# A change to a kernel

A Trainium2 kernel in Tile for eight cores. Each change is traced through the code before it is run; then its result is given, and at the end why.

## The inputs

From the reference program:

~~~python
kernel_name = 'mk_recurrent_d1_jaxref_r8_341a5f'
_drawn_inputs = setup_float32
def setup_float32(seed: int=0):
    np.random.seed(seed)
    _w = jnp.asarray
    def _L0_attn_setup():
        import jax, jax.numpy as jnp
        import numpy as np
        import math
        B, S, DM = (1, 256, 512)
        H, HKV, HD = (32, 8, 128)
        EPS = 1e-06
        NEG_INF = -1e+30
        def _alibi_slopes(n_heads: int) -> np.ndarray:
            start = 2 ** (-2 ** (-(math.log2(n_heads) - 3)))
            return np.array([start * start ** i for i in range(n_heads)], dtype=np.float32)
        def _rmsnorm(t, w):
            tf = t.astype(jnp.float32)
            inv = jax.lax.rsqrt(jnp.mean(tf * tf, axis=-1, keepdims=True) + EPS)
            return (tf * inv * w).astype(t.dtype)
        key = jax.random.key(0)
        ks = jax.random.split(key, 5)
        std = 0.02
        return {'x': jax.random.normal(ks[0], (B, S, DM), dtype=jnp.float32), 'Wq': jax.random.normal(ks[1], (H * HD, DM), dtype=jnp.float32) * std, 'Wk': jax.random.normal(ks[2], (HKV * HD, DM), dtype=jnp.float32) * std, 'Wv': jax.random.normal(ks[3], (HKV * HD, DM), dtype=jnp.float32) * std, 'Wo': jax.random.normal(ks[4], (H * HD, DM), dtype=jnp.float32).T * (std / math.sqrt(2 * 32)), 'q_norm_w': jnp.ones((HD,), dtype=jnp.float32), 'k_norm_w': jnp.ones((HD,), dtype=jnp.float32)}
    _L0_attn_in = _L0_attn_setup()
    def _L0_ffn_setup():
        import jax, jax.numpy as jnp
        import numpy as np
        B, S, H, I = (4, 256, 512, 1376)
        key = jax.random.key(0)
        k0, k1, k2, k3 = jax.random.split(key, 4)
        scale = 0.02
        return {'x': jax.random.normal(k0, (B, S, H), dtype=jnp.float32), 'w_gate': jax.random.normal(k1, (I, H), dtype=jnp.float32) * scale, 'w_up': jax.random.normal(k2, (I, H), dtype=jnp.float32) * scale, 'w_down': jax.random.normal(k3, (H, I), dtype=jnp.float32) * scale}
    _L0_ffn_in = _L0_ffn_setup()
    _d = {'L0_attn_x': _L0_attn_in['x'], 'L0_attn_Wq': _L0_attn_in['Wq'], 'L0_attn_Wk': _L0_attn_in['Wk'], 'L0_attn_Wv': _L0_attn_in['Wv'], 'L0_attn_Wo': _L0_attn_in['Wo'], 'L0_attn_q_norm_w': _L0_attn_in['q_norm_w'], 'L0_attn_k_norm_w': _L0_attn_in['k_norm_w'], 'L0_ffn_w_gate': _L0_ffn_in['w_gate'], 'L0_ffn_w_up': _L0_ffn_in['w_up'], 'L0_ffn_w_down': _L0_ffn_in['w_down']}
    _x0 = _d['L0_attn_x']
    _d['L0_attn_x'] = jax.random.normal(jax.random.fold_in(jax.random.key(0), 1), (2, 1024, 512), dtype=_x0.dtype)
    del _x0
    return _d
def setup_float32(seed=0):
    import zlib
    import numpy as np
    out = dict(_drawn_inputs(seed))
    spreads = {'L0_attn_q_norm_w': (1.0, 0.6), 'L0_attn_k_norm_w': (1.0, 0.6)}
    factors = {'L0_attn_Wq': 8.0,
     'L0_attn_Wk': 8.0,
     'L0_attn_Wv': 8.0,
     'L0_attn_Wo': 8.0,
     'L0_ffn_w_gate': 8.0,
     'L0_ffn_w_up': 8.0,
     'L0_ffn_w_down': 8.0}
    for name, (base, spread) in spreads.items():
        noise = np.random.default_rng([zlib.crc32(name.encode()), seed]).standard_normal(out[name].shape)
        drawn = base * np.exp(spread * noise) if base else spread * noise
        out[name] = jnp.asarray(drawn.astype(out[name].dtype))
    for name, factor in factors.items():
        out[name] = (out[name] * factor).astype(out[name].dtype)
    return out
def setup_inputs():
    return {k: jnp.asarray(v).astype(jnp.bfloat16) for k, v in setup_float32(0).items()}
~~~

## The kernel

This version passes the check below.

~~~python
import math
from contextlib import ExitStack
import numpy as np
import concourse.bass as bass
from concourse import mybir
from concourse.kernels.custom_comms.mesh import tile_mesh_allgather_device, tile_mesh_einops_device
F = mybir.ActivationFunctionType
A = mybir.AluOpType
X8 = ("core_a", "core_b", "hbm")
G8 = [list(range(8))]
SHIFT = 32.0
S, DM, H, HKV, HD, I = 1024, 512, 32, 8, 128, 1376
AC = [(0, 0, 4), (0, 4, 4), (1, 4, 4), (1, 0, 4)]
CH = [(0, 0, 0, 4, 0), (1, 0, 4, 4, 64), (2, 1, 4, 4, 0), (3, 1, 0, 2, 64), (3, 1, 2, 2, 96)]
def input_shard_spec():
    return {
        "L0_attn_Wq": (X8, None),
        "L0_attn_Wk": (X8, None),
        "L0_attn_Wv": (X8, None),
        "L0_attn_Wo": (None, X8),
    }
def _slopes():
    start = 2 ** (-(2 ** (-(math.log2(H) - 3))))
    s = np.array([start * start**i for i in range(H)], dtype=np.float32)
    return np.ascontiguousarray(s.reshape(8, 4)).astype(np.float32)
def kernel(tc, ins, outs):
    nc = tc.nc
    bf, f32, i32 = mybir.dt.bfloat16, mybir.dt.float32, mybir.dt.int32
    x, out = ins["L0_attn_x"], outs[0]
    pid = nc.gpsimd.partition_id()
    slopes_d = nc.inline_tensor(_slopes())
    with (
        tc.sbuf_pool(name="const", bufs=1) as cp,
        tc.sbuf_pool(name="work", bufs=2) as wp,
        tc.psum_pool(name="ps", bufs=2) as ps,
        tc.manual_schedule(engines={mybir.EngineType.SP, mybir.EngineType.Pool}),
        ExitStack() as early,
    ):
        xf = x.rearrange("b s d -> (b s) d")
        of = out.rearrange("b s d -> (b s) d")
        ep = early.enter_context(tc.sbuf_pool(name="early", bufs=1))
        wqkv = ep.tile([128, 4, 768], bf, name="wqkv")
        xT = [ep.tile([128, 4, 1024], bf, name=f"xT{b}") for b in range(2)]
        xt = ep.tile([128, 8, 512], bf, name="xt")
        xo = cp.tile([64, len(CH), 512], bf, name="xo")
        xo2 = cp.tile([128, 2, 512], bf, name="xo2")
        slo = cp.tile([128, 4], f32, name="slo")
        qkn = cp.tile([128, 2], bf, name="qkn")
        def load_xT(b, half):
            nc.sync.dma_start_transpose(out=xT[b][:, :, half * 512 : half * 512 + 512], in_=x[b][half * 512 : half * 512 + 512, :])
        nc.sync.dma_start_transpose(out=wqkv[:, :, 0:512], in_=ins["L0_attn_Wq"][:, :])
        nc.sync.dma_start_transpose(out=wqkv[:, :, 512:640], in_=ins["L0_attn_Wk"][:, :])
        nc.sync.dma_start_transpose(out=wqkv[:, :, 640:768], in_=ins["L0_attn_Wv"][:, :])
        load_xT(0, 0)
        xv = xf.rearrange("(t p) d -> p t d", p=128)
        nc.sync.dma_start(out=xt[:, 0:4], in_=xv[:, 0:4])
        load_xT(0, 1)
        nc.sync.dma_start(out=xt[:, 4:8], in_=xv[:, 4:8])
        load_xT(1, 0)
        nc.scalar.dma_start(out=qkn[:, 0:1], in_=ins["L0_attn_q_norm_w"].rearrange("(p o) -> p o", o=1))
        nc.scalar.dma_start(out=qkn[:, 1:2], in_=ins["L0_attn_k_norm_w"].rearrange("(p o) -> p o", o=1))
        slo1 = cp.tile([1, 4], f32, name="slo1")
        nc.gpsimd.dma_start(out=slo1[:], in_=slopes_d[bass.ds(pid, 1), :])
        cpl = cp.tile([128, 1], f32, name="cpl")
        nc.vector.memset(cpl[:], SHIFT)
        ones = cp.tile([128, 128], bf, name="ones")
        nc.vector.memset(ones[:], 1.0 / 512)
        u = ep.tile([128, 1024], f32, name="u")
        nc.gpsimd.iota(u[:], pattern=[[-1, 1024]], base=0, channel_multiplier=1, allow_small_or_imprecise_dtypes=True)
        nc.gpsimd.affine_select(out=u[:], in_=u[:], pattern=[[1, 1024]], compare_op=A.is_ge, fill=-1e30, base=0, channel_multiplier=-1)
        idn = cp.tile([128, 128], bf, name="idn")
        nc.gpsimd.memset(idn[:], 0.0)
        nc.gpsimd.affine_select(out=idn[:], in_=idn[:], pattern=[[-1, 128]], compare_op=A.not_equal, fill=1.0, base=0, channel_multiplier=1)
        vx = [cp.tile([128, 8, 129], bf, name=f"vx{b}") for b in range(2)]
        for b in range(2):
            nc.gpsimd.memset(vx[b][:, :, 128:129], 1.0)
        qkw = cp.tile([128, 1], f32, name="qkw")
        nc.vector.tensor_tensor(out=qkw[:], in0=qkn[:, 0:1], in1=qkn[:, 1:2], op=A.mult)
        onef = cp.tile([1, 128], f32, name="onef")
        nc.vector.memset(onef[:], 1.0)
        wc = ep.tile([128, 4, 768], bf, name="wc")
        wm = ep.tile([128, 768], bf, name="wm")
        psl = ps.tile([128, 4], f32, name="psl", tag="o")
        def means():
            nc.tensor.matmul(psl[:], lhsT=onef[:], rhs=slo1[:], start=True, stop=True)
            nc.vector.tensor_copy(slo[:], psl[:])
            for c0, c1 in ((0, 512), (512, 768)):
                pm = ps.tile([128, 512], f32, name="pm", tag="m")
                for k in range(4):
                    nc.tensor.matmul(pm[:, 0 : c1 - c0], lhsT=ones[:], rhs=wqkv[:, k, c0:c1], start=k == 0, stop=k == 3)
                nc.vector.tensor_copy(wm[:, c0:c1], pm[:, 0 : c1 - c0])
                for k in range(4):
                    nc.vector.tensor_tensor(out=wc[:, k, c0:c1], in0=wqkv[:, k, c0:c1], in1=wm[:, c0:c1], op=A.subtract)
        dec = cp.tile([128, 4, 1024], bf, name="dec")
        def decays():
            for h in range(4):
                nc.scalar.activation(dec[:, h, :], u[:], F.Exp, scale=slo[:, h : h + 1], bias=cpl[:])
        def rsqrt(dst, src, shp, nm):
            y = wp.tile(shp, f32, name=f"y{nm}", bufs=2)
            t = wp.tile(shp, f32, name=f"t{nm}", bufs=2)
            nc.vector.tensor_scalar(out=y[:].bitcast(i32), in0=src.bitcast(i32), scalar1=-0.5, scalar2=float(0x5F3759DF), op0=A.mult, op1=A.add)
            for it in range(3):
                o = dst if it == 2 else y[:]
                nc.vector.tensor_tensor(out=t[:], in0=y[:], in1=y[:], op=A.mult)
                nc.vector.scalar_tensor_tensor(out=t[:], in0=t[:], scalar=-0.5, in1=src, op0=A.mult, op1=A.mult)
                nc.vector.scalar_tensor_tensor(out=o, in0=t[:], scalar=1.5, in1=y[:], op0=A.add, op1=A.mult)
        mv = cp.tile([128, 16, 2], f32, name="mv")
        ve = cp.tile([128, 16], f32, name="ve")
        rv = cp.tile([128, 16], f32, name="rv")
        def sums(t0):
            st = wp.tile([128, 2, 6], f32, name="st")
            for i in range(2):
                nc.vector.bn_stats(out=st[:, i], in_=xt[:, (t0 + i) % 8, :])
            return st
        def variances(t0, st):
            for i in range(2):
                nc.vector.bn_aggr(out=mv[:, t0 + i], in_=st[:, i])
            nc.vector.tensor_scalar(out=ve[:, t0 : t0 + 2].unsqueeze(2), in0=mv[:, t0 : t0 + 2, 1:2], scalar1=1e-5, scalar2=None, op0=A.add)
        def rstd(t0):
            nc.scalar.sqrt(rv[:, t0 : t0 + 2], ve[:, t0 : t0 + 2])
            nc.vector.reciprocal(rv[:, t0 : t0 + 2], rv[:, t0 : t0 + 2])
        qkT = [cp.tile([128, 8, 5, 128], bf, name=f"qkT{b}") for b in range(2)]
        kT = [cp.tile([128, 1024], bf, name=f"kT{b}") for b in range(2)]
        def qkv_units(b, t0):
            st = {}
            T = b * 8 + t0
            def mm(i):
                def q():
                    if i == 0:
                        st["ssq"] = wp.tile([128, 2, 5], f32, name="ssq", bufs=3)
                        st["p2"] = ps.tile([128, 2, 256], f32, name="p2", tag="mo"[T // 2 % 2])
                    p1 = ps.tile([128, 512], f32, name="p1", tag="s", bufs=4)
                    st[i] = p1
                    for k in range(4):
                        nc.tensor.matmul(p1[:], lhsT=xT[b][:, k, (t0 + i) * 128 : (t0 + i + 1) * 128], rhs=wc[:, k, 0:512], start=k == 0, stop=k == 3)
                    squares(i, range(4))
                def kv():
                    for k in range(4):
                        nc.tensor.matmul(st["p2"][:, i, :], lhsT=xT[b][:, k, (t0 + i) * 128 : (t0 + i + 1) * 128], rhs=wc[:, k, 512:768], start=k == 0, stop=k == 3)
                    if i == 1:
                        squares(0, (4,))
                        squares(1, (4,))
                return [q, kv]
            def squares(i, js):
                for j in js:
                    junk = ep.tile([128, 128], bf, name="junk", bufs=2)
                    src = st[i][:, j * 128 : (j + 1) * 128] if j < 4 else st["p2"][:, i, 0:128]
                    nc.scalar.activation(junk[:], src, F.Square, accum_out=st["ssq"][:, i, j : j + 1])
            def vcopy():
                for i in range(2):
                    nc.scalar.mul(vx[b][:, t0 + i, 0:128], st["p2"][:, i, 128:256], rv[:, T + i : T + i + 1])
            def norm1():
                st["z"] = z = wp.tile([128, 2, 5], f32, name="z", bufs=2)
                nc.vector.scalar_tensor_tensor(out=z[:], in0=st["ssq"][:], scalar=1e6 / 128, in1=ve[:, T : T + 2].unsqueeze(2).to_broadcast([128, 2, 5]), op0=A.mult, op1=A.add)
            def norm2():
                z = st["z"]
                ri = wp.tile([128, 2, 5], f32, name="ri", bufs=2)
                nc.scalar.activation(z[:], z[:], F.Sqrt, scale=1e-6)
                nc.vector.reciprocal(ri[:], z[:])
                qk = ep.tile([128, 2, 5, 128], bf, name="qk", bufs=2)
                nc.vector.tensor_tensor(out=qk[:, :, 4], in0=st["p2"][:, :, 0:128], in1=ri[:, :, 4:5].to_broadcast([128, 2, 128]), op=A.mult)
                for i in range(2):
                    nc.vector.tensor_tensor(
                        out=qk[:, i, 0:4],
                        in0=st[i][:].rearrange("p (h d) -> p h d", h=4),
                        in1=ri[:, i, 0:4].unsqueeze(2).to_broadcast([128, 4, 128]),
                        op=A.mult,
                    )
                nc.sync.dma_start_transpose(out=qkT[b][:, t0 : t0 + 2].rearrange("p t h d -> p (t h) d"), in_=qk[:].rearrange("p t h d -> p (t h d)"))
                after_pair(b, t0)
            (qa, ka), (qb, kb) = mm(0), mm(1)
            return qa, qb, ka, kb, vcopy, norm1, norm2
        def scale_k(b, t0, n):
            nc.vector.tensor_scalar(out=kT[b][:, t0 * 128 : (t0 + n) * 128].rearrange("p (t d) -> p t d", t=n), in0=qkT[b][:, t0 : t0 + n, 4, :], scalar1=qkw[:], scalar2=None, op0=A.mult)
        wgT = cp.tile([128, 4, I], bf, name="wgT")
        wuT = cp.tile([128, 4, I], bf, name="wuT")
        wdT = cp.tile([128, 11, 512], bf, name="wdT")
        woT = cp.tile([128, 4, 512], bf, name="woT")
        HI = 688
        def tload(o, i):
            return lambda: nc.sync.dma_start_transpose(out=o, in_=i)
        gu = [
            tload(wT[:, :, r0 : r0 + HI], ins[nm][r0 : r0 + HI, :])
            for r0 in (0, HI)
            for wT, nm in ((wgT, "L0_ffn_w_gate"), (wuT, "L0_ffn_w_up"))
        ]
        wd = [tload(wdT[:, a : a + n, :], ins["L0_ffn_w_down"][:, c0 : c0 + n * 128]) for a, n, c0 in ((0, 5, 0), (5, 5, 640), (10, 1, I - 128))]
        loads = {
            (0, 0): [lambda: load_xT(1, 1)],
            (0, 2): [],
            (0, 4): gu[0:1],
            (0, 6): [tload(woT[:], ins["L0_attn_Wo"][:, :])],
            (1, 0): gu[1:2],
            (1, 2): gu[2:3],
            (1, 4): gu[3:4],
            (1, 6): wd,
        }
        def after_pair(b, t0):
            for f in loads[b, t0]:
                f()
        xnoT = [cp.tile([128, 4, 128], bf, name=f"xnoT{b}") for b in range(2)]
        inter = cp.tile([128, 11, 256], bf, name="inter")
        gT = cp.tile([128, 4, 256], f32, name="gT")
        def own_loads():
            for c, (_, b, qb0, nqb, co) in enumerate(CH):
                w = nqb * 16
                row = xf[bass.ds(pid * w + b * S + qb0 * 128, w), :]
                nc.gpsimd.dma_start(out=xo2[co : co + w, b, :], in_=row)
            for c, (_, b, qb0, nqb, co) in enumerate(CH):
                w = nqb * 16
                nc.gpsimd.dma_start(out=xo[0:w, c, :], in_=xf[bass.ds(pid * w + b * S + qb0 * 128, w), :])
        def own_ln(b):
            def f():
                st = wp.tile([128, 6], f32, name="st")
                m2 = wp.tile([128, 2], f32, name="m2")
                v1 = wp.tile([128, 1], f32, name="v1")
                r1 = wp.tile([128, 1], f32, name="r1")
                nc.vector.bn_stats(out=st[:], in_=xo2[:, b, :])
                nc.vector.bn_aggr(out=m2[:], in_=st[:])
                nc.vector.tensor_scalar(out=v1[:], in0=m2[:, 1:2], scalar1=1e-5, scalar2=None, op0=A.add)
                rsqrt(r1[:], v1[:], [128, 1], "o")
                xn = wp.tile([128, 512], bf, name="xn")
                nc.vector.tensor_scalar(out=xn[:], in0=xo2[:, b, :], scalar1=m2[:, 0:1], scalar2=r1[:], op0=A.subtract, op1=A.mult)
                pT = ps.tile([128, 4, 128], bf, name="m", tag="m")
                for k in range(4):
                    nc.tensor.transpose(pT[:, k, :], xn[:, k * 128 : (k + 1) * 128], idn[:])
                nc.vector.tensor_copy(xnoT[b][:], pT[:])
            return f
        def ffn_up(i):
            st = {}
            def half(w):
                def f():
                    c0 = i * 128 if i < 10 else I - 128
                    if w == 0:
                        st["p"] = ps.tile([128, 512], f32, name="m", tag="m")
                    pg = st["p"]
                    for b in range(2):
                        for k in range(4):
                            nc.tensor.matmul(pg[:, w * 256 + b * 128 : w * 256 + b * 128 + 128], lhsT=(wgT, wuT)[w][:, k, c0 : c0 + 128], rhs=xnoT[b][:, k, :], start=k == 0, stop=k == 3)
                    if w == 1:
                        th = wp.tile([128, 256], f32, name="th", bufs=2)
                        nc.scalar.activation(th[:], pg[:, 0:256], F.Tanh, scale=0.5)
                        t1 = wp.tile([128, 256], f32, name="t1", bufs=2)
                        nc.vector.scalar_tensor_tensor(out=t1[:], in0=th[:], scalar=1.0, in1=pg[:, 0:256], op0=A.add, op1=A.mult)
                        nc.vector.tensor_tensor(out=inter[:, i, :], in0=t1[:], in1=pg[:, 256:512], op=A.mult)
                return f
            return [half(0), half(1)]
        def ffn_down(d):
            st = {}
            def part(i0, i1):
                def f():
                    if i0 == 0:
                        st["p"] = ps.tile([128, 512], f32, name="m", tag="m")
                        if d == 0:
                            nc.vector.memset(wdT[0:32, 10, :], 0.0)
                    pg = st["p"]
                    for i in range(i0, i1):
                        nc.tensor.matmul(pg[:, 0:256], lhsT=wdT[:, i, d * 128 : (d + 1) * 128], rhs=inter[:, i, :], start=i == 0, stop=i == 10)
                    if i1 == 11:
                        th = wp.tile([128, 256], f32, name="th", bufs=2)
                        nc.scalar.activation(th[:], pg[:, 0:256], F.Tanh, scale=0.25)
                        nc.vector.scalar_tensor_tensor(out=gT[:, d, :], in0=th[:], scalar=1.0, in1=pg[:, 0:256], op0=A.add, op1=A.mult)
                return f
            return [part(0, 4), part(4, 8), part(8, 11)]
        rinv = cp.tile([128, 2, 4, 8], f32, name="rinv")
        SC = 1.0 / math.sqrt(HD)
        loc, ats, attnTs, parts, reds = {}, {}, {}, {}, {}
        def s_units(n):
            c, h = divmod(n, 4)
            b, q0, nqb = AC[c]
            segs = [(kb, max(q0, kb), (q0 + nqb - max(q0, kb)) * 128) for kb in range(q0 + nqb)]
            banks = []
            for sg in sorted(segs, key=lambda g: -g[2]):
                for bk in banks:
                    if sum(g[2] for g in bk) + sg[2] <= 512:
                        bk.append(sg)
                        break
                else:
                    banks.append([sg])
            def unit(bk):
                def f():
                    pt = ps.tile([128, 512], f32, name="pt", tag="s", bufs=4)
                    pr = wp.tile([128, 512], bf, name="pr", bufs=20)
                    off = 0
                    for kb, qs, wd in bk:
                        nc.tensor.matmul(pt[:, off : off + wd], lhsT=kT[b][:, kb * 128 : (kb + 1) * 128], rhs=qkT[b][:, qs : q0 + nqb, h, :], start=True, stop=True)
                        loc[n, kb] = (pr, off, qs)
                        off += wd
                    nc.scalar.activation(pr[:, 0:off], pt[:, 0:off], F.Exp, scale=SC)
                    off = 0
                    for kb, qs, wd in bk:
                        c0 = (qs - kb) * 128
                        nc.vector.tensor_tensor(out=pr[:, off : off + wd], in0=pr[:, off : off + wd], in1=dec[:, h, c0 : c0 + wd], op=A.mult)
                        off += wd
                return f
            return [unit(bk) for bk in banks]
        def pv_units(n):
            c, h = divmod(n, 4)
            b, q0, nqb = AC[c]
            st = {}
            def unit(half, j, k0, k1):
                def f():
                    qb = q0 + half * 2 + j
                    if n not in ats:
                        ats[n] = wp.tile([128, nqb, 128], bf, name=f"at{nqb}", tag="at", bufs=3)
                    if j == 0 and k0 == 0:
                        st["po"] = ps.tile([128, 2, 129], f32, name="o", tag="o")
                    po = st["po"]
                    for kb in range(k0, k1):
                        pr, off, qs = loc[n, kb]
                        o = off + (qb - qs) * 128
                        nc.tensor.matmul(po[:, j, :], lhsT=pr[:, o : o + 128], rhs=vx[b][:, kb, :], start=kb == 0, stop=kb == qb)
                    if j == 1 and k1 == qb + 1:
                        ri = rinv[:, b, h, q0 + half * 2 : q0 + half * 2 + 2]
                        nc.vector.reciprocal(ri.unsqueeze(2), po[:, :, 128:129])
                        nc.vector.tensor_tensor(out=ats[n][:, half * 2 : half * 2 + 2, :], in0=po[:, :, 0:128], in1=ri.unsqueeze(2).to_broadcast([128, 2, 128]), op=A.mult)
                return f
            us = []
            for half in range(nqb // 2):
                for j in range(2):
                    nk = q0 + half * 2 + j + 1
                    cuts = [0, nk] if nk <= 4 else [0, nk // 2, nk]
                    us += [unit(half, j, a, e) for a, e in zip(cuts, cuts[1:])]
            return us
        def t_unit(n):
            def f():
                c, h = divmod(n, 4)
                nqb = AC[c][2]
                if h == 0:
                    attnTs[c] = wp.tile([128, 4, nqb * 128], bf, name=f"attnT{nqb}", tag="attnT", bufs=3)
                pT = ps.tile([128, nqb * 128], bf, name="m", tag="m")
                for j in range(nqb):
                    nc.tensor.transpose(pT[:, j * 128 : (j + 1) * 128], ats[n][:, j, :], idn[:])
                nc.vector.tensor_copy(attnTs[c][:, h, :], pT[:])
            return f
        def oproj(c):
            ac, b, q0, nqb, co = CH[c]
            w, nt = nqb * 16, nqb * 128
            o = (q0 - AC[ac][1]) * 128
            def unit(d):
                def f():
                    if d == 0:
                        parts[c] = wp.tile([128, 8, 4, w], bf, name=f"part{nqb}", tag="part", bufs=3)
                    pp = ps.tile([128, nt], f32, name="m", tag="m")
                    for h in range(4):
                        nc.tensor.matmul(pp[:], lhsT=woT[:, h, d * 128 : (d + 1) * 128], rhs=attnTs[ac][:, h, o : o + nt], start=h == 0, stop=h == 3)
                    nc.scalar.copy(parts[c][:, :, d, :], pp[:].rearrange("p (s t) -> p s t", s=8))
                return f
            return [unit(d) for d in range(4)]
        def scatter(c):
            def f():
                nqb = CH[c][3]
                reds[c] = wp.tile([128, 4 * nqb * 16], bf, name=f"red{nqb}", tag="red", bufs=5)
                tile_mesh_einops_device(tc, reds[c][:], parts[c][:].rearrange("p s d t -> p s (d t)"), reduce="R P S F -> S P F", replica_groups=G8, op=A.add, stream=f"rs{c % 2}")
            return f
        def final(c):
            def f():
                _, b, q0, nqb, co = CH[c]
                w, nt = nqb * 16, nqb * 128
                prod = wp.tile([128, 4, w], bf, name=f"prod{nqb}", tag="prod", bufs=2)
                nc.vector.scalar_tensor_tensor(out=prod[:], in0=reds[c][:].rearrange("p (d t) -> p d t", d=4), scalar=0.25, in1=gT[:, :, b * 128 + co : b * 128 + co + w], op0=A.mult, op1=A.mult)
                pT = ps.tile([w, 512], bf, name="m", tag="m")
                for d in range(4):
                    nc.tensor.transpose(pT[:, d * 128 : (d + 1) * 128], prod[:, d, :], idn[:])
                fo = wp.tile([w, 512], bf, name=f"fo{nqb}", tag="fo", bufs=2)
                nc.vector.tensor_tensor(out=fo[:], in0=pT[:], in1=xo[0:w, c, :], op=A.add)
                every = lp.tile([w, 8, 512], bf, name=f"every{c}")
                tile_mesh_allgather_device(tc, every[:], fo[:], "R p f -> S p R f", replica_groups=G8, stream=f"ag{c % 2}")
                row = b * S + q0 * 128
                nc.sync.dma_start(out=of[row : row + nt, :].rearrange("(r p) f -> p r f", r=8), in_=every[:])
            return f
        def merge(*streams):
            tagged = []
            for si, s in enumerate(streams):
                for i, f in enumerate(s):
                    tagged.append(((i + 0.5) / len(s), si, i, f))
            for *_, f in sorted(tagged, key=lambda g: g[:3]):
                f()
        def run(fs):
            for f in fs:
                f()
        own_loads()
        with tc.manual_schedule(engines={mybir.EngineType.Activation, mybir.EngineType.DVE}):
            means()
            decays()
            variances(0, sums(0))
            variances(2, sums(2))
            nc.sync.dma_start(out=xt[:, 0:4], in_=xv[:, 8:12])
            prev = None
            for i, (b, t0) in enumerate((b, t0) for b in range(2) for t0 in range(0, 8, 2)):
                qa, qb, ka, kb, vcopy, norm1, norm2 = qkv_units(b, t0)
                if prev:
                    prev()
                qa()
                qb()
                rstd(i * 2)
                ka()
                kb()
                vcopy()
                if i < 6:
                    st = sums(i * 2 + 4)
                norm1()
                if i < 6:
                    variances(i * 2 + 4, st)
                if i == 1:
                    nc.sync.dma_start(out=xt[:, 4:8], in_=xv[:, 12:16])
                if i == 4:
                    scale_k(0, 0, 4)
                if i == 6:
                    scale_k(0, 4, 4)
                prev = norm2
            prev()
        for t0 in (0, 4):
            scale_k(1, t0, 4)
        early.close()
        lp = early.enter_context(tc.sbuf_pool(name="late", bufs=1))
        up = [ffn_up(i) for i in range(11)]
        dn = [ffn_down(d) for d in range(4)]
        fill = {
            0: [own_ln(0), own_ln(1)],
            1: up[0] + up[1],
            2: up[2] + up[3],
            3: up[4],
            4: up[5] + up[6],
            5: up[7],
            6: up[8],
            7: up[9] + up[10],
            8: dn[0] + dn[1],
            9: oproj(0) + [scatter(0)],
            10: dn[2],
            11: dn[3],
            12: oproj(1) + [scatter(1)],
            13: oproj(2)[:2] + [final(0)],
            14: oproj(2)[2:] + [scatter(2)],
            15: [final(1)],
        }
        N = 4 * len(AC)
        run(s_units(0))
        for n in range(N):
            pv = pv_units(n)
            if n:
                pv.insert(1, t_unit(n - 1))
            merge(s_units(n + 1) if n + 1 < N else [], pv, fill.get(n, []))
        t_unit(N - 1)()
        for c in (3, 4):
            run(oproj(c))
            scatter(c)()
        for c in (2, 3, 4):
            final(c)()
~~~

## The check

Each version is built for the chip and then run in the instruction-level simulator with its race detector on. The run must end, and the outputs must be finite and agree with the reference within bounds. A version can fail by a data race, a semaphore race, a deadlock, NaN or inf, wrong values, a read of memory that it has not written, or a refusal by the build. The simulator fills memory that was never written with NaN and refuses most reads of bytes that still belong to an earlier tile. Tile gives a tile its slot at its first write; tiles of one tag take their slots in the order in which the code first writes them, while other ready work may be reordered; a deadlock over slots is found when the kernel is built.

## Change 1, to the kernel above

~~~diff
--- before.py
+++ after.py
@@ -107,10 +107,12 @@
         mv = cp.tile([128, 16, 2], f32, name="mv")
         ve = cp.tile([128, 16], f32, name="ve")
         rv = cp.tile([128, 16], f32, name="rv")
-        def sums(t0):
+        def sums(t0, between=None):
             st = wp.tile([128, 2, 6], f32, name="st")
             for i in range(2):
                 nc.vector.bn_stats(out=st[:, i], in_=xt[:, (t0 + i) % 8, :])
+                if between and i == 0:
+                    between()
             return st
         def variances(t0, st):
             for i in range(2):
@@ -353,21 +355,24 @@
                 reds[c] = wp.tile([128, 4 * nqb * 16], bf, name=f"red{nqb}", tag="red", bufs=5)
                 tile_mesh_einops_device(tc, reds[c][:], parts[c][:].rearrange("p s d t -> p s (d t)"), reduce="R P S F -> S P F", replica_groups=G8, op=A.add, stream=f"rs{c % 2}")
             return f
-        def final(c):
+        def final(*cs):
             def f():
-                _, b, q0, nqb, co = CH[c]
-                w, nt = nqb * 16, nqb * 128
-                prod = wp.tile([128, 4, w], bf, name=f"prod{nqb}", tag="prod", bufs=2)
-                nc.vector.scalar_tensor_tensor(out=prod[:], in0=reds[c][:].rearrange("p (d t) -> p d t", d=4), scalar=0.25, in1=gT[:, :, b * 128 + co : b * 128 + co + w], op0=A.mult, op1=A.mult)
-                pT = ps.tile([w, 512], bf, name="m", tag="m")
-                for d in range(4):
-                    nc.tensor.transpose(pT[:, d * 128 : (d + 1) * 128], prod[:, d, :], idn[:])
-                fo = wp.tile([w, 512], bf, name=f"fo{nqb}", tag="fo", bufs=2)
-                nc.vector.tensor_tensor(out=fo[:], in0=pT[:], in1=xo[0:w, c, :], op=A.add)
-                every = lp.tile([w, 8, 512], bf, name=f"every{c}")
-                tile_mesh_allgather_device(tc, every[:], fo[:], "R p f -> S p R f", replica_groups=G8, stream=f"ag{c % 2}")
-                row = b * S + q0 * 128
-                nc.sync.dma_start(out=of[row : row + nt, :].rearrange("(r p) f -> p r f", r=8), in_=every[:])
+                w = CH[cs[0]][3] * 16
+                fo = wp.tile([w, len(cs), 512], bf, name=f"fo{len(cs)}_{w}", bufs=2)
+                for i, c in enumerate(cs):
+                    _, b, q0, nqb, co = CH[c]
+                    prod = wp.tile([128, 4, w], bf, name=f"prod{nqb}", tag="prod", bufs=2)
+                    nc.vector.scalar_tensor_tensor(out=prod[:], in0=reds[c][:].rearrange("p (d t) -> p d t", d=4), scalar=0.25, in1=gT[:, :, b * 128 + co : b * 128 + co + w], op0=A.mult, op1=A.mult)
+                    pT = ps.tile([w, 512], bf, name="m", tag="m")
+                    for d in range(4):
+                        nc.tensor.transpose(pT[:, d * 128 : (d + 1) * 128], prod[:, d, :], idn[:])
+                    nc.vector.tensor_tensor(out=fo[:, i], in0=pT[:], in1=xo[0:w, c, :], op=A.add)
+                every = lp.tile([w, 8, len(cs), 512], bf, name=f"every{cs[0]}")
+                tile_mesh_allgather_device(tc, every[:].rearrange("p r c f -> p r (c f)"), fo[:].rearrange("p c f -> p (c f)"), "R p f -> S p R f", replica_groups=G8, stream=f"ag{cs[0] % 2}")
+                for i, c in enumerate(cs):
+                    _, b, q0, nqb, co = CH[c]
+                    row = b * S + q0 * 128
+                    nc.sync.dma_start(out=of[row : row + nqb * 128, :].rearrange("(r p) f -> p r f", r=8), in_=every[:, :, i])
             return f
         def merge(*streams):
             tagged = []
@@ -398,10 +403,9 @@
                 kb()
                 vcopy()
                 if i < 6:
-                    st = sums(i * 2 + 4)
-                norm1()
-                if i < 6:
-                    variances(i * 2 + 4, st)
+                    variances(i * 2 + 4, sums(i * 2 + 4, norm1))
+                else:
+                    norm1()
                 if i == 1:
                     nc.sync.dma_start(out=xt[:, 4:8], in_=xv[:, 12:16])
                 if i == 4:
@@ -417,22 +421,20 @@
         up = [ffn_up(i) for i in range(11)]
         dn = [ffn_down(d) for d in range(4)]
         fill = {
-            0: [own_ln(0), own_ln(1)],
-            1: up[0] + up[1],
-            2: up[2] + up[3],
-            3: up[4],
-            4: up[5] + up[6],
-            5: up[7],
-            6: up[8],
-            7: up[9] + up[10],
-            8: dn[0] + dn[1],
-            9: oproj(0) + [scatter(0)],
-            10: dn[2],
+            1: [own_ln(0), own_ln(1)],
+            2: up[0] + up[1],
+            3: up[2] + up[3],
+            4: up[4] + up[5],
+            5: up[6] + up[7],
+            6: oproj(0),
+            7: [scatter(0)] + up[8] + up[9],
+            8: up[10] + dn[0],
+            9: oproj(1) + [scatter(1)],
+            10: dn[1] + dn[2],
             11: dn[3],
-            12: oproj(1) + [scatter(1)],
-            13: oproj(2)[:2] + [final(0)],
-            14: oproj(2)[2:] + [scatter(2)],
-            15: [final(1)],
+            12: [lambda: None] * 3 + oproj(2) + [scatter(2)],
+            13: [final(0, 1)],
+            15: [final(2)],
         }
         N = 4 * len(AC)
         run(s_units(0))
@@ -445,5 +447,5 @@
         for c in (3, 4):
             run(oproj(c))
             scatter(c)()
-        for c in (2, 3, 4):
+        for c in (3, 4):
             final(c)()
~~~

### Trace

1. The hunks in order.
- `sums(t0, between=None)` calls `between()` after its first `bn_stats`.
- `final(*cs)` takes several chunks. It writes one `fo` `[w, len(cs), 512]` with its own name per shape, and one `every` `[w, 8, len(cs), 512]`. It makes one allgather on `ag{cs[0] % 2}` and one output DMA per chunk.
- The loop over pairs passes `norm1` as `between` for i < 6 and calls it directly otherwise.
- `fill` is rearranged: `own_ln` moves to 1, `up`/`dn` shift, `oproj(0)` moves to 6, `scatter(0)` to 7, `oproj(1)`+`scatter(1)` to 9, `oproj(2)`+`scatter(2)` to 12 behind three empty units, `final(0, 1)` to 13 and `final(2)` to 15.
- The tail runs `final` for 3 and 4 only.

2. `norm1` between two `bn_stats`. DVE is under manual order in this block. For i=0 the DVE order becomes the reciprocal of `rstd(0)`, `bn_stats` on xt tile 4, `norm1` for T=0, `bn_stats` on tile 5, two `bn_aggr`, then the write of `ve[:, 4:6]`. `norm1` reads `ve[:, 0:2]`, written by `variances(0, ...)` before the loop, and `ssq`, filled by squares on ScalarE. Could ScalarE wait on the second `bn_stats`? Its items ahead of the squares are the `sqrt` of `ve[:, 0:2]` and work on p1 and p2. `vcopy` needs the reciprocal, which stands before `norm1` on DVE. No arrow leads from the second `bn_stats` back into `norm1`, so there is no cycle.

3. The refill of xt. At i=1 `sums(6)` reads tiles 6 and 7, and `nc.sync.dma_start(out=xt[:, 4:8], ...)` still follows in code. At i=2 `sums(8)` reads slots 0 and 1, refilled before the loop. At i=5 `sums(14)` reads slots 6 and 7, refilled at i=1. `st` is returned complete before `variances` reads it. For i=6 and 7 `norm1` reads `ve[:, 12:14]` and `ve[:, 14:16]`, written at i=4 and 5. This closes.

4. FFN order after the shift. `own_ln` at n=1 writes `xnoT`; `up[0]` first reads it at n=2. The ups run 0-1, 2-3, 4-5, 6-7, 8-9 over n=2, 3, 4, 5, 7, and `up[10]` leads the list at n=8. Does `dn[0]`, in that same list, read `inter[:, 10]` early? `merge` keeps a list's order, so `up[10]`'s second half is traced before `dn[0]`'s first part. `dn[1]` and `dn[2]` come at 10, `dn[3]` at 11, so all four slices of `gT` precede `final(0, 1)` at 13. `wdT` rows 0..31 of block 10 are still zeroed when `d == 0`, the first `dn` run.

5. `oproj` against `t_unit`. `oproj(0)` at 6 reads `attnTs[0]`, whose last head comes from `t_unit(3)` at n=4. `oproj(1)` at 9 needs `t_unit(7)`, run at n=8. `oproj(2)` at 12 needs `t_unit(11)`, which runs inside that same merge. There AC[3] is `(1, 0, 4)`, so nk is 1, 2, 3, 4 and every `cuts` has one piece: four PV units, five with the transpose at index 1. Its key is 1.5/5 = 0.30. The fill list has 3+4+1 = 8 entries, and `oproj(2)` begins at index 3 with key 3.5/8 = 0.4375. The transpose and its copy into `attnTs[2][:, 3]` are traced first. Without the three empty units the first key would be 0.5/5 = 0.10 and a head would be missing; those units settle it.

6. Slots of the work tags. `attnTs[3]` is written by `t_unit(12)` at n=13 and needs the slot of `attnTs[0]`, last read at n=6. `parts` take three slots at 6, 9 and 12; `parts[3]` in the tail waits on `scatter(0)`, issued at 7. `red` has five slots for five chunks. `prod` has two: chunks 0, 1, then 2 reusing a slot read by transposes already traced.

7. PSUM tag `m`, two banks. A live `ffn_up` tile spans two units and an `ffn_down` tile three; the only other `m` tile meeting them is a `t_unit` tile, finished within its own unit. At n=10 the order can be dn[1], t, dn[2]: t takes the second bank, and dn[2] needs only one of the two banks free, t's after its copy or dn[1]'s after its last part, both traced before it. At 6, 9 and 12 each `oproj` unit evacuates its own tile. In `final(0, 1)` each `pT` is read by its add before the next is written. No slot waits for a later release.

8. The body of `final`. For (0, 1), w = 4*16 = 64 for both chunks; for 2 it is 64, for 3 and 4 it is 32. `fo[:, 0]` and `fo[:, 1]` cover every byte of `fo` before the gather reads `(c f)`, 1024 elements. `every` as `p r (c f)` is contiguous. Each output reads `every[:, :, i]`, `[64, 8, 512]`, against `(r p) f -> p r f` with p = 512/8 = 64. Chunk 0 goes to rows 0..511, chunk 1 to 512..1023, chunk 2 to 1536..2047, chunks 3 and 4 to 1024..1279 and 1280..1535. Nothing is missed or doubled. `gT` columns 0..63 and 64..127 match `co`. The add takes one PSUM input and one SBUF input, both starting at partition 0, so the rules for VectorE operands hold.

9. SBUF space, in bytes per partition with 32-byte padding. Const: 94,944 (largest parts: qkT 20,480, wgT and wuT 22,016, wdT 11,264, dec 8,192). Work before: 60,800. `fo` was 2*1,024 = 2,048 and is now 2*2,048 + 2*1,024 + 2*1,024 = 8,192, giving 66,944. Early: 48,128. Sum: 210,016. The Trainium skill's page "SBUF — State Buffer" gives about 208 KiB usable, so about 2,800 remain. Late: 16,384 + 3*8,192 = 40,960, unchanged, for a sum of 202,848. The printed tiles fit. What the mesh helpers allocate is left out here.

10. Collective order. Calls run rs0, rs1, rs0, ag0 (0 and 1), ag0 (2), rs1, rs0, ag1 (3), ag0 (4), the same on all cores. Does a gather block the scatter it needs? `final(0, 1)` needs reds 0 and 1, scattered at 7 and 9; `final(2)` needs `scatter(2)` at 12. Every producer stands earlier. Two consecutive gathers now share ag0, with destinations `every0` and `every2` in distinct bytes. The helper's handshake is left out; in the previous order ag0 already served chunks 0, 2 and 4 with two widths.

11. `scatter(0)` now precedes the reads of `wdT`, so the transposing loads of `wd` might still be in flight. The page "Debugging Trainium Hangs" warns of crossbar transposes beside remote writes. Tile serialises transposes against remote-DMA sends, and the `wd` loads are issued before the main loop; the receiving side rests on the helper's unprinted handshake.

12. Weighing: no printed line gives a certain fault. The riskiest new read is `attnTs[2]` in `oproj(2)` at n=12, closed by `[lambda: None] * 3` (0.4375 after 0.30). What remains open is the narrow space margin together with helper scratch, and the back-to-back use of ag0. The version is expected to pass; a build refusal for space would be the next likeliest result.

Verdict before the run: it passes the check (chance of passing: 77 in 100).

### Result

The version passed the check.

## Why change 1 passed

A near version read memory that it had not written, or went out of bounds:

~~~text
concourse.bass_interp.WorkerFailure: Worker process crashed during simulation: 1 (exit code 1), 2 (exit code 1), 3 (exit code 1), 4 (exit code 1), 5 (exit code 1), 6 (exit code 1), 7 (exit code 1), 8 (exit code 1)
Worker 1 raised RuntimeError: Attempt to read data for sbuf tensor attnT4_1645 (id: 269) accessed memory that's uninitialized
(The other workers' errors are in this exception's `raised`, and on stderr.)
~~~

From that version to this one:

~~~diff
--- before.py
+++ after.py
@@ -433,5 +433,5 @@
             10: dn[1] + dn[2],
             11: dn[3],
-            12: oproj(2) + [scatter(2)],
+            12: [lambda: None] * 3 + oproj(2) + [scatter(2)],
             13: [final(0, 1)],
             15: [final(2)],
~~~

The easiest place to break is `attnTs[2]` at n = 12. Head 3 of that tile is written only by `t_unit(11)`, which sits in the same merge as `oproj(2)`, and every `oproj` unit reads all four heads through `attnTs[ac][:, h, o : o + nt]`.

`merge` sorts by `(i + 0.5) / len(s)`, and that sets the order in which the code writes and reads. AC[3] is `(1, 0, 4)`, so nk is 1 to 4 and no unit is cut: four PV units, five with the transpose at index 1, key 1.5/5 = 0.30.

In the near version the fill has five entries, so the first `oproj(2)` unit has key 0.5/5 = 0.10 and is traced before the transpose. The second ties at 0.30 and follows it, because `pv` is the earlier stream. One unit is thus enough to read head 3 before its write. The message names an `attnT4` tile with uninitialized memory. All four `attnTs` tiles carry that name, but the one line that differs moves only `oproj(2)` and `scatter(2)`, and of these only `oproj(2)` reads such a tile, `attnTs[2]`.

With `[lambda: None] * 3` the fill has eight entries and the first unit's key is 3.5/8 = 0.4375, after the transpose. The rule is Tile's: it orders a read after writes already traced, so a read traced first has no writer to wait for. In the kernel before the change `oproj(2)` began at n = 13, after `t_unit(11)`.

The trace in hindsight. The forecast was right. Step 5 decided it: its keys 0.30, 0.4375 and 0.10 recount correctly, and its "a head would be missing" is what the near run reported.

Step 2 is false in "Its items ahead of the squares are the `sqrt`": the four Exp of `decays()` also stand ahead on ScalarE, and the `sqrt` follows the eight squares of `p1` and stands ahead only of the two on `p2`. The Exp need `slo`, `cpl` and `u`, none of which depends on the second `bn_stats`, so its conclusion holds. Step 8's "Each output reads `every[:, :, i]`, `[64, 8, 512]`" holds for chunks 0 to 2 only; chunks 3 and 4 read `[32, 8, 512]` with p = 256/8 = 32, which also fits.

Steps 9, 10 and 11 rested partly on the unprinted mesh helpers. The pass settles that the build found space and that the repeated `ag0` raised no reported race in this run; transposes beside remote writes on a chip were not run. The byte sums 210,016 and 202,848 recount correctly.

To carry over. When work is moved between lists that a proportional merge interleaves, recompute the keys of the last producer and the first consumer in that merge, since list lengths decide which is traced first. Filler entries that do nothing can be what keeps the order right.
